# A change to a kernel

A Trainium2 kernel in raw Bass. Each change is traced through the code before it is run; then its result is given, and at the end why.

## The inputs

The reference program's inputs, by name, type and shape:

~~~text
x: float32 [4, 512, 256]
ctx_2048: float32 [4, 1601, 512]
mask_BxS2_if0: int32 [4, 1601]
L0_xattn_W_in: float32 [256, 256]
L0_xattn_b_in: float32 [256]
L0_xattn_g_res: float32 [256]
L0_xattn_g_init: float32 [512]
L0_ffn_gate_w: float32 [256, 8]
L0_ffn_w1: float32 [8, 256, 1024]
L0_ffn_w3: float32 [8, 256, 1024]
L0_ffn_w2: float32 [8, 1024, 256]
~~~

## The kernel

This version passes the check below. Parts that the changes do not touch are left out, as marked.

~~~python
import math
from contextlib import ExitStack
import numpy as np
import concourse.bass as bass
from concourse import mybir
P = 128
B, S, D = 4, 512, 256
S2, CD = 1601, 512
E, F = 8, 1024
T = B * S
TPB = S // P
PAIRS = TPB // 2
KD, KF = D // P, F // P
HALF = F // 2
# ... lines 15 to 17 left out
STEP_PAIRS = BLOCKS // 2
TABLE = 2 + 2 * STEP_PAIRS + 3
Q = 32
NQ = P // Q
# ... lines 22 to 24 left out
FIELDS = 11
OUT_INIT = 48
CH = -(-S2 // P)
FULL = S2 // CH
PIECES = 4
# ... lines 30 to 36 stand in the diff
    logp = np.float32(-EPS_LOGP)
    dt = np.float32(-np.log(-np.expm1(logp)))
    a, c = float(np.exp(-dt)), float(np.exp(logp))
    decay = [c * a ** k for k in range(P) if c * a ** k >= float(np.finfo(np.float32).tiny)]
    stack = ExitStack()
    with stack:
        def sb(name, shape, dtype, on=stack):
            return on.enter_context(nc.sbuf_tensor(name, shape, dtype))
# ... lines 45 to 50 stand in the diff
        tri = sb("tri", [P, P], f32)
        ones = sb("ones", [P, E], f32)
        tri_b, ones_b, ident_b = (sb(n, [P, P], bf16) for n in ("tri_b", "ones_b", "ident_b"))
        decayT = sb("decayT", [P, 2 * P], f32)
        iota_f = sb("iota_f", [P, P], f32)
        iota_b = sb("iota_b", [P, P], bf16)
        ids_f = sb("ids_f", [P, T // P + 1], f32)
# ... lines 58 to 69 left out
        raw_chunk = raw[:, :, :].rearrange("p s (m c) -> p (s m) c", m=3)
        with ExitStack() as early:
# ... lines 72 to 80 stand in the diff
        hmul = sb("hmul", [P, F], f32)
        dep, hp = (t[:, :].rearrange("p (j d) -> p j d", d=D) for t in (gact, hmul))
        with ExitStack() as early:
            sb("first_slot", [P, 2, RAW], f32, early)
            x_all = sb("x_all", [P, B * TPB, D], f32, early)
# ... lines 86 to 95 stand in the diff
        up_hi, up_lo = (split[:, :, n, 0:UP].rearrange("p s (m k f) -> p s m k f", m=2, k=KD) for n in range(2))
        split_chunk = split[:, :, :, :].rearrange("p s n (m c) -> p (s n m) c", m=3)
        dn_hi, dn_lo = (split[:, :, n, UP:RAW].rearrange("p s (k d) -> p s k d", k=KF) for n in range(2))
# ... lines 99 to 119 left out
        wts = sb("wts", [P, 2, B * TPB], f32)
# ... lines 121 to 123 left out
        rank = sb("rank", [P, 2, B * TPB], i32)
        rank_lo = sb("rank_lo", [P, 2, B * TPB], i32)
        rank_hi = sb("rank_hi", [P, 2, B * TPB], i32)
        rank_lof = sb("rank_lof", [P, 2, B * TPB], f32)
# ... lines 128 to 138 stand in the diff
            ln_f = sb("ln_f", [P, 4, B, CH], f32, early)
            keep = sb("keep", [P, 4 * NBC], f32, early)
            ln_s = sb("ln_s", [P, 4, B, CH], f32, early)
            ln_c = sb("ln_c", [P, 4, NBC], i32, early)
# ... lines 143 to 159 left out
        steps = sb("steps", [P, 4], f32)
        low = sb("low", [P, 4], f32)
        fields = sb("fields", [P, FIELDS], f32)
        weights = sb("weights", [P, FIELDS], f32)
        word = sb("word", [P, 1], f32)
        table = sb("table", [1, TABLE], i32)
# ... lines 166 to 171 stand in the diff
        xT_lo = sb("xT_lo", [P, 2, KD, P], f32r)
        yblk = sb("yblk", [P, 2, D], f32)
        iota_i = yblk[:, 0, 0:P].bitcast(i32)
        ids_i = yblk[:, 1, 0:T // P + 1].bitcast(i32)
        bank = [stack.enter_context(nc.psum_tensor(f"bank{n}", [P, HALF], f32)) for n in range(8)]
        pT, pH, pD = bank[0:2], bank[2:4], bank[4:6]
        p_logit = bank[7][:, 192:192 + TPB * E]
        p_rank = bank[6][:, 64:64 + TPB * E]
        p_total = bank[6][:, 128:128 + E]
# ... lines 181 to 188 stand in the diff
        p_hT = bank[4:6]
        p_xT = bank[6][:, 0:D]
        p_y = bank[7][:, 0:D]
        names = """lens_in small_in consts keep_ready bytes_ready iota_ready wT_ready scan_ready prefix_ready
            carry_step onehot_ready count_ready bmask_ready plugmm_ready plug_ready gw_ready pad_ready
            ids_ready base_step affine_step sq_ready st1_ready mv1_ready vin_ready rs_ready nb1_ready
            hn_ready tn_ready hnT_ready hp_ready depmm_ready dep_ready hmm_ready xd_ready x1_ready
# ... lines 196 to 207 stand in the diff
        dep_rows = [sem(f"dep_rows{b}") for b in range(B)]
# ... lines 209 to 214 stand in the diff
        def pair(t, n):
            return t[:, 2 * n:2 * n + 2, :].rearrange("p j d -> p (j d)")
        def raw_piece(eng, e, slot, signal, m, n):
            if m < 2:
                cols = slice((n & 1) * HALF, (n & 1) * HALF + HALF)
                rows = (w1, w3)[m][ds(e, 1)].rearrange("o (k p) n -> k p o n", p=P)[n >> 1][:, :, cols]
                eng.dma_start(raw_up[:, ds(slot, 1), m, n >> 1, cols], rows).then_inc(signal, 16)
            else:
                rows = w2[ds(e, 1)].rearrange("o (k b j) n -> b j (o k) n", b=NQ, j=Q)
                eng.dma_start(raw_dn[n:P:NQ, ds(slot, 1)], rows[n]).then_inc(signal, 16)
# ... lines 225 to 239 left out
        def settle(eng):
            eng.sem_inc(s[f"settled_{'pool' if eng is nc.gpsimd else 'sp'}"], 1)
# ... lines 242 to 251 left out
        def after(i, n):
            return not isinstance(i, int) or i >= n
# ... lines 254 to 270 left out
        def _(sp):
# ... lines 272 to 285 left out
            sp.dma_start(bin_[:, :], b_in.unsqueeze(0).broadcast_to([P, D])).then_inc(s["small_in"], 16)
            sp.dma_start(win[:, :, :], w_in.rearrange("(k p) n -> p k n", p=P)).then_inc(s["small_in"], 16)
            with nc.allow_non_contiguous_dma(reason="256 elements"):
                sp.dma_start(gres[:, :], g_res.rearrange("(k p) -> p k", p=P)).then_inc(s["small_in"], 16)
            sp.dma_start(gate[:, :, :], gate_w.rearrange("(k p) n -> p k n", p=P)).then_inc(s["small_in"], 16)
# ... lines 291 to 294 left out
            sp.wait_ge(s["pad_ready"], 1)
            sp.dma_start(z_dram[T:T + P, :], zeros[:, :]).then_inc(s["z_rows"], 16)
            def next_ctx(b):
                sp.wait_ge(s["hp_ready"], TPB * (b - 1))
                sp.wait_ge(s["sq_ready"], TPB * (b - 1))
                load_ctx(b)
            def dep_out(b):
                sp.wait_ge(s["dep_ready"], PAIRS * (b + 1))
                sp.dma_start(depool_dram[b].rearrange("(j p) d -> p j d", p=P), dep).then_inc(dep_rows[b], 16)
            def x1_out(b):
                sp.wait_ge(s["x1_ready"], PAIRS * (b + 1))
                sp.dma_start(out[b * S:(b + 1) * S, :].rearrange("(j p) d -> p j d", p=P),
                             x_all[:, b * TPB:(b + 1) * TPB, :]).then_inc(s["x1_rows"], 16)
            def z_rows_out(b):
                sp.wait_ge(s["z_ready"], TPB * (b + 1))
# ... lines 310 to 325 left out
            z_rows_out(1)
            x1_out(2)
# ... lines 328 to 333 stand in the diff
                    sp.wait_ge(s["swap_ready"], 2 * i + part + 1)
                    if after(i, 2):
                        settle(sp)
                        sp.wait_ge(swapped[q][part], 16 * half)
# ... lines 338 to 340 left out
                for part in range(2):
                    sp.wait_ge(parked[q][part], 16 * (half + 1))
                    if after(i, 2):
                        settle(sp)
                        sp.wait_ge(s[f"hT{part}lo_ready"], i - 1)
# ... lines 346 to 352 left out
            for q in range(2):
                for part in range(2):
                    sp.wait_ge(swapped[q][part], ((less_two + 3 - q) >> 1) * 16)
                    settle(sp)
        @block.gpsimd
        def _(pool):
            pool.memset(ident[:, :], 0.0).then_inc(s["affine_step"], 1)
# ... lines 360 to 376 left out
            def pad_out():
                pool.wait_ge(s["pad_ready"], 1)
                for a, n in ((0, P // 2), (P // 2, P // 4), (P * 3 // 4, P // 4)):
                    pool.dma_start(out[T + a:T + a + n, :], zeros[0:n, :]).then_inc(s["added_rows"], 16)
# ... lines 381 to 407 left out
            pow2(1)
            gather(3)
# ... lines 410 to 428 stand in the diff
                pool.indirect_dma_start(out[:, :], bass.IndirectOffsetOnAxis(ap=itok[:, q:q + 1], axis=0),
                                        yblk[:, q, :], None, compute_op=ALU.add).then_inc(s["added_rows"], 16)
# ... lines 431 to 436 left out
            less_two = blocks_less_two(pool)
            pool.wait_ge(s["table_ready"], 1)
# ... lines 439 to 444 stand in the diff
                        old = e.with_bounds(min_val=0, max_val=E - 3)
                        if n == 0:
                            pool.wait_ge(s["lo_ready"], old * 3 + m + 1)
                            settle(pool)
# ... lines 449 to 452 left out
            def step(i, q, half, word):
                e = expert(word)
                pool.wait_ge(s["xT_done"], i + 2)
                settle(pool)
# ... lines 457 to 462 stand in the diff
                if after(i, 2):
# ... lines 464 to 469 stand in the diff
            at_end(pool, less_two, drain)
            pool.wait_ge(s["added_rows"], OUT_INIT + 32 + less_two * 16)
            settle(pool)
# ... lines 473 to 476 left out
        def _(act):
# ... lines 478 to 508 left out
            def transposed_second(b):
                if b >= 1:
                    act.wait_ge(s["logit_mm"], b)
# ... lines 512 to 543 left out
            norm_second(3)
# ... lines 545 to 550 stand in the diff
                act.wait_ge(z_out[b], 16)
            def xT(i, q):
                act.wait_ge(s["xT_done"], i + 1)
                act.activation(xT_hi[:, q], p_xT, ACT.Copy).then_inc(s["xThi_ready"], 1)
            def hT(q, half, part):
                act.wait_ge(swapped[q][part], 16 * half)
# ... lines 557 to 559 left out
            def hT_last(i, q, part):
                act.wait_ge(s[f"th{part}_done"], 1)
                ks = slice(part * KF // 2, (part + 1) * KF // 2)
                act.activation(hT_hi[:, q, ks], p_hT[part][:, :], ACT.Copy)\
                   .then_inc(s["drainhi_ready"], 1)
            def silu(i, half):
# ... lines 566 to 575 stand in the diff
                xT(i + 1, 1 - q)
# ... lines 577 to 584 stand in the diff
                        act.wait_ge(s["y_done"], i - 1 + ((word >> LONE_BIT) & 1))
# ... lines 586 to 591 left out
                        split_hi(act, raw3, 1)
# ... lines 593 to 605 stand in the diff
            over_steps(act, step)
            at_end(act, less_two, drain)
        @block.vector
        def _(dve):
# ... lines 610 to 618 left out
            dve.tensor_copy(iota_f[:, :], iota_i).then_inc(s["iota_ready"], 1)
            dve.tensor_copy(ids_f[:, :], ids_i).then_inc(s["ids_ready"], 1)
            dve.wait_ge(s["iota_ready"], 1)
            dve.tensor_copy(iota_b[:, :], iota_f[:, :]).then_inc(s["iota_ready"], 1)
            dve.tensor_scalar(iota_m8[:, :], iota_f[:, 0:TPB], -8.0, None, ALU.add).then_inc(s["iota_ready"], 1)
            for n, value in enumerate((1, 1 << PREV_BIT, F_OWN, F_CHUNK, F_BOTH, F_LOAD1, F_LOAD3, F_LOAD2, F_RUN,
                                       1 << CHUNK_BIT, 1 << LONE_BIT)):
                dve.memset(weights[:, n:n + 1], float(value)).then_inc(s["bf16_ready"], 1)
# ... lines 627 to 635 stand in the diff
                dve.wait_ge(s["keep_ready"], 3)
# ... lines 637 to 667 left out
                dve.tensor_scalar(lowok, low, float(S), None, ALU.is_le).then_inc(s["carry_step"], 1)
                dve.tensor_scalar(lowneg, low, float(65536 + 1 - S), None, ALU.is_ge).then_inc(s["carry_step"], 1)
                dve.tensor_scalar(idx, low, float(S - 1), None, ALU.add).then_inc(s["carry_step"], 1)
                dve.wait_ge(s["carry_step"], n + 5)
                dve.scalar_tensor_tensor(ok0, high, 0.0, lowok, ALU.is_equal, ALU.mult).then_inc(s["carry_step"], 1)
# ... lines 673 to 768 left out
            def route(b):
# ... lines 770 to 784 left out
                dve.tensor_tensor(oh[:, :, tiles, :], iota_f[:, 0:E].unsqueeze(1).unsqueeze(1)
                                  .broadcast_to([P, 2, TPB, E]),
                                  topf[:, :, :].unsqueeze(3).broadcast_to([P, 2, TPB, E]),
                                  ALU.is_equal).then_inc(s["oh_ready"], 1)
# ... lines 789 to 791 left out
            def places(b):
                tiles = slice(b * TPB, (b + 1) * TPB)
                dve.wait_ge(s["egap_ready"], b + 1)
                dve.tensor_scalar(den[:, :], egap[:, :], 1.0, None, ALU.add).then_inc(s["den_ready"], 1)
                dve.wait_ge(s["den_ready"], b + 1)
                dve.reciprocal(wts[:, 0, tiles], den[:, :]).then_inc(s["wts_ready"], 1)
                dve.wait_ge(s["wts_ready"], 2 * b + 1)
                dve.tensor_tensor(wts[:, 1, tiles], egap[:, :], wts[:, 0, tiles], ALU.mult)\
                   .then_inc(s["wts_ready"], 1)
# ... lines 801 to 806 left out
                dve.tensor_tensor(base[:, :], base[:, :], p_total, ALU.add).then_inc(s["base_step"], 1)
# ... lines 808 to 813 left out
                dve.tensor_reduce(blk[:, :, tiles], posm[:, :, :, :], AX.X, ALU.add).then_inc(s["rank_ready"], 1)
# ... lines 815 to 822 left out
                dve.tensor_copy(rank_lof[:, :, tiles], rank_lo[:, :, tiles]).then_inc(s["rank_ready"], 1)
# ... lines 824 to 833 stand in the diff
                dve.wait_ge(s["wT_ready"], 1)
                for k in range(KD):
                    dve.tensor_scalar(win[:, k, :], p_win[:, k * D:(k + 1) * D], gres[:, k:k + 1], None, ALU.mult)\
# ... lines 837 to 878 left out
            count = [0]
            def tbl(ins):
                count[0] += 1
# ... lines 882 to 888 stand in the diff
            tbl(dve.tensor_tensor_scan(cum[:, :], ones[:, 0:E], nblk[:, :], 0.0, ALU.mult, ALU.add))
            tbl(dve.tensor_tensor(start[:, :], cum[:, :], nblk[:, :], ALU.subtract))
            dve.wait_ge(s["count_ready"], B)
            tbl(dve.tensor_tensor(startm, oh[:, :, :, :].rearrange("p r j e -> p (r j) e"),
                                  start[:, :].unsqueeze(1).broadcast_to([P, N_LIST, E]), ALU.mult))
            blk_v = blk[:, :, :].rearrange("p r j -> p (r j)")
# ... lines 895 to 930 stand in the diff
            dve.wait_ge(s["idx_step"], 3)
            dve.scalar_tensor_tensor(idx_all[:, :], number[:, :], -1.0, unused[:, :], ALU.add, ALU.add)\
               .then_inc(s["idx_ready"], 1)
            dve.wait_ge(s["idx_ready"], 1)
            dve.tensor_copy(gidx[:, :], idx_all[:, 0:2]).then_inc(s["gidx_ready"], 2)
            dve.tensor_scalar(blocks_i[:, :], cum[0:1, E - 1:E], -2.0, None, ALU.add).then_inc(s["blocks_ready"], 1)
            at = ids_f[:, 0:1]
            done, last_, done_blocks, done_before = (stepm[:, n, :] for n in range(4))
            dve.tensor_scalar(done, cum[:, :], at, None, ALU.is_lt).then_inc(s["fields_ready"], 1)
            dve.tensor_scalar(last_, cum[:, :], at, None, ALU.is_equal).then_inc(s["fields_ready"], 1)
            dve.scalar_tensor_tensor(done_blocks, cum[:, :], at, nblk[:, :], ALU.is_lt, ALU.mult)\
               .then_inc(s["fields_ready"], 1)
            dve.tensor_scalar(done_before, cum[:, :], -2.0, at, ALU.subtract, ALU.is_lt)\
               .then_inc(s["fields_ready"], 1)
            dve.wait_ge(s["fields_ready"], 4)
            dve.tensor_reduce(steps[:, :], stepm[:, :, :], AX.X, ALU.add).then_inc(s["fields_ready"], 1)
            dve.wait_ge(s["fields_ready"], 5)
# ... lines 948 to 951 left out
            dve.scalar_tensor_tensor(j_, at, 1.0, before_, ALU.subtract, ALU.subtract).then_inc(s["fields_ready"], 1)
            dve.tensor_scalar(f_e, e_, float(E - 1), None, ALU.min).then_inc(s["fields_ready"], 1)
            dve.tensor_scalar(f_before, e_before, float(E - 1), None, ALU.min).then_inc(s["fields_ready"], 1)
            dve.tensor_scalar(low2, e_, float(E - 2), None, ALU.is_le).then_inc(s["fields_ready"], 1)
            dve.tensor_scalar(low3, e_, float(E - 3), None, ALU.is_le).then_inc(s["fields_ready"], 1)
            dve.tensor_scalar(f_run, cum[:, E - 1:E], at, None, ALU.is_ge).then_inc(s["fields_ready"], 1)
            dve.tensor_scalar(f_lone, e_, e_before, 2.0, ALU.subtract, ALU.is_ge).then_inc(s["fields_ready"], 1)
            dve.wait_ge(s["fields_ready"], 12)
            dve.tensor_scalar(f_own, j_, 0.0, None, ALU.is_equal).then_inc(s["fields_ready"], 1)
            dve.scalar_tensor_tensor(f_load1, j_, 0.0, low3, ALU.is_equal, ALU.mult).then_inc(s["fields_ready"], 1)
            dve.tensor_scalar(f_m, j_, 2.0, None, ALU.is_equal).then_inc(s["fields_ready"], 1)
            dve.scalar_tensor_tensor(f_both, j_, 1.0, last_, ALU.is_le, ALU.mult).then_inc(s["fields_ready"], 1)
            dve.scalar_tensor_tensor(some_, j_, 1.0, last_, ALU.is_ge, ALU.max).then_inc(s["fields_ready"], 1)
            dve.scalar_tensor_tensor(f_chunk, j_, 2.0, low2, ALU.is_le, ALU.mult).then_inc(s["fields_ready"], 1)
            dve.scalar_tensor_tensor(only_, j_, 0.0, last_, ALU.is_equal, ALU.mult).then_inc(s["fields_ready"], 1)
            dve.wait_ge(s["fields_ready"], 19)
            dve.tensor_tensor(f_chunk, f_chunk, some_, ALU.mult).then_inc(s["fields_ready"], 1)
            dve.scalar_tensor_tensor(f_load3, j_, 1.0, only_, ALU.is_equal, ALU.add).then_inc(s["fields_ready"], 1)
            dve.scalar_tensor_tensor(f_load2, j_, 2.0, f_both, ALU.is_equal, ALU.add).then_inc(s["fields_ready"], 1)
            dve.wait_ge(s["fields_ready"], 22)
            dve.tensor_scalar(fields[:, 6:8], fields[:, 6:8], low3, None, ALU.mult).then_inc(s["fields_ready"], 1)
            dve.wait_ge(s["fields_ready"], 23)
            dve.tensor_tensor(fields[:, :], fields[:, :], weights[:, :], ALU.mult).then_inc(s["fields_ready"], 1)
            dve.wait_ge(s["fields_ready"], 24)
# ... lines 976 to 994 stand in the diff
                                  xT_hi[:, q].bitcast(f32).rearrange("p k t -> p (k t)"), ALU.subtract)\
                   .then_inc(s["xTlo_ready"], 1)
            def h(i, part):
                cols = slice(part * HALF, (part + 1) * HALF)
# ... lines 999 to 1001 left out
            def turn(i, q, half, part):
                dve.wait_ge(s[f"h{part}_done"], i + 1)
                if after(i, 2):
                    dve.wait_ge(parked[q][part], 16 * half)
# ... lines 1006 to 1020 left out
            def hT_last(i, q, part):
                dve.wait_ge(s["drainhi_ready"], part + 1)
                ks = slice(part * KF // 2, (part + 1) * KF // 2)
                dve.tensor_tensor(hT_lo[:, q, ks].rearrange("p k t -> p (k t)"), p_hT[part][:, :],
                                  hT_hi[:, q, ks].bitcast(f32).rearrange("p k t -> p (k t)"), ALU.subtract)\
                   .then_inc(s["drainlo_ready"], 1)
# ... lines 1027 to 1036 stand in the diff
                dve.wait_ge(s["hi_ready"], 2)
                dve.tensor_tensor(up_lo[:, 0, :, :, cols], raw_up[:, 0, :, :, cols],
                                  up_hi[:, 0, :, :, cols].bitcast(f32), ALU.subtract)\
                   .then_inc(s["lo_first"], 1)
            def step(i, q, half, word):
# ... lines 1042 to 1045 left out
                turn(i, q, half, 0)
                xT(i + 1, 1 - q)
# ... lines 1048 to 1059 stand in the diff
                with dve.If(word & F_CHUNK):
                    raw3 = ((e + 1) & 1) * 3
# ... lines 1062 to 1069 left out
                dve.wait_ge(z_out[b], 16)
            first_up(0)
# ... lines 1072 to 1079 stand in the diff
                hT(i - 1, 1 - q, 1)
                hT_last(i, q, 0)
# ... lines 1082 to 1088 left out
        def _(pe):
# ... lines 1090 to 1094 left out
            def boundaries(b):
                pe.wait_ge(s["onehot_ready"], b + 2)
                for k in range(CH):
                    mm = pe.matmul(p_count[:, b * TPB:(b + 1) * TPB], onehot_lo[:, b % 2, k, :],
                                   onehot_hi[:, b * CH + k, :], start=(k == 0), stop=(k == CH - 1))
                mm.then_inc(s["count_ready"], 1)
            def plugs():
                pe.wait_ge(s["bmask_ready"], 1)
                pe.wait_ge(s["bf16_ready"], 4 + FIELDS)
# ... lines 1104 to 1106 left out
                for j in range(TPB - 1):
                    more = TPB - 1 - j
                    mm = pe.matmul(p_plug.rearrange("p (b j) -> p b j", j=TPB)[:, :, j + 1:TPB], ones_b[:, :],
                                   bmask[:, :, j:j + 1].broadcast_to([P, B, more]),
                                   start=False, stop=(j == TPB - 2))
                mm.then_inc(s["plugmm_ready"], 1)
            def transposes(src, j, signal):
                for k in range(KD):
                    mm = pe.transpose(pT[j // 2][:, (j % 2) * D + k * P:(j % 2) * D + (k + 1) * P],
                                      src[:, j, k * P:(k + 1) * P], ident[:, :])
                mm.then_inc(signal, 1)
            def depool(b):
# ... lines 1119 to 1122 left out
                for j in range(TPB):
                    pe.wait_ge(s["hp_ready"], b * TPB + j + 1)
                    acc = pD[j // 2][:, (j % 2) * D:(j % 2 + 1) * D]
                    mm = pe.matmul(acc, decayT[:, 0:P], hp[:, j, :], start=True, stop=(j == 0))
                    if j:
                        mm = pe.matmul(acc, decayT[:, P:2 * P], hp[:, j - 1, :], start=False, stop=True)
# ... lines 1129 to 1137 left out
            def through_win(b):
# ... lines 1139 to 1142 left out
                for j in range(TPB):
                    pe.wait_ge(s["hnT_ready"], b * PAIRS + j // 2 + 1)
                    for k in range(KD):
                        mm = pe.matmul(pH[j // 2][:, (j % 2) * D:(j % 2 + 1) * D],
                                       hnT[b % 2][:, j, k * P:(k + 1) * P], win[:, k, :],
                                       start=(k == 0), stop=(k == KD - 1))
                    mm.then_inc(s["hmm_ready"], 1)
# ... lines 1150 to 1156 left out
            def logits_of(b):
                if b >= 1:
                    pe.wait_ge(s["logit_ready"], b)
                for j in range(TPB):
                    pe.wait_ge(s["zT_ready"], b * PAIRS + j // 2 + 1)
                    for k in range(KD):
                        mm = pe.matmul(p_logit[:, j * E:(j + 1) * E], zT[:, j, k * P:(k + 1) * P], gate[:, k, :],
                                       start=(k == 0), stop=(k == KD - 1))
                mm.then_inc(s["logit_mm"], 1)
            def ranks(b):
# ... lines 1167 to 1170 left out
                for j in range(TPB - 1):
                    more = TPB - 1 - j
                    pe.matmul(p_rank.rearrange("p (j e) -> p j e", e=E)[:, j + 1:TPB, :], ones_b[:, :],
                              picked[:, j:j + 1, :].broadcast_to([P, more, E]), start=False, stop=(j == TPB - 2))
# ... lines 1175 to 1185 stand in the diff
            pe.wait_ge(s["small_in"], 16 * 5)
            for k in range(KD):
                for m in range(KD):
                    mm = pe.transpose(p_win[:, k * D + m * P:k * D + (m + 1) * P], win[:, m, k * P:(k + 1) * P],
                                      ident[:, :])
            mm.then_inc(s["wT_ready"], 1)
# ... lines 1192 to 1215 left out
            router(3)
            ranks(2)
# ... lines 1218 to 1225 stand in the diff
                for n, (xp, wp) in enumerate(((x_hi, w_hi), (x_hi, w_lo), (x_lo, w_hi))):
                    for out_, w_ in zip(acc, wp):
                        mm = pe.matmul(out_, xp, w_, start=start and n == 0, stop=stop and n == 2)
                return mm
            def xT(i, q, half):
                pe.wait_ge(blk_in[q], 16 * (half + 1))
                for k in range(KD):
                    mm = pe.transpose(p_xT[:, k * P:(k + 1) * P], xblk[:, q, k * P:(k + 1) * P], ident[:, :])
                mm.then_inc(s["xT_done"], 1)
            def up(slot, q, part):
# ... lines 1236 to 1238 left out
                for k in range(KD):
                    mm = three((p_gate[part][:, :], p_lin[part][:, :]), xT_hi[:, q, k, :], xT_lo[:, q, k, :],
                               weights(up_hi, k), weights(up_lo, k), k == 0, k == KD - 1)
                mm.then_inc(s[f"up{part}_done"], 1)
            def hT_last(part):
                pe.wait_ge(s["drainperm_ready"], part + 1)
                for k in range(KF // 2):
                    f0 = (part * KF // 2 + k) * P
                    mm = pe.transpose(p_hT[part][:, k * P:(k + 1) * P], gact[:, f0:f0 + P], ident[:, :])
                mm.then_inc(s[f"th{part}_done"], 1)
            def down(i, q, e, slot, ready, counts):
                pe.wait_ge(ready[0], counts[0])
                pe.wait_ge(s["y_ready"], i + 2)
                pe.wait_ge(s["lo_ready"], e * 3 + 3)
                for k in range(KF):
# ... lines 1254 to 1256 left out
                    mm = three((p_y,), hT_hi[:, q, k, :], hT_lo[:, q, k, :], w_hi, w_lo, k == 0, k == KF - 1)
                mm.then_inc(s["y_done"], 1)
            swapped_lo = s["hT0lo_ready"], s["hT1lo_ready"]
            def step(i, q, half, word):
# ... lines 1261 to 1268 left out
                xT(i + 1, 1 - q, half + q)
                if after(i, 1):
                    pe.wait_ge(s["h1_done"], i)
# ... lines 1272 to 1279 stand in the diff
                hT_last(0)
                hT_last(1)
# ... lines 1282 to 1284 left out
            pe.sem_inc(s["y_done"], 1)
# ... lines 1286 to 1307 left out
~~~

## The check

Each version is built for the chip and then run in the instruction-level simulator with its race detector on. The run must end, and the outputs must be finite and agree with the reference within bounds. A version can fail by a data race, a semaphore race, a deadlock, NaN or inf, wrong values, a read of memory that it has not written, or a refusal by the build. The simulator fills memory that was never written with NaN and refuses most reads of bytes that still belong to an earlier tile.

## Change 1, to the kernel above

~~~diff
--- before.py
+++ after.py
@@ -30,7 +30,7 @@
 RAW_SEM = 16 * 3 * PIECES
 KH = KF // 2
 def build(nc, x, ctx, lens, w_in, b_in, g_res, g_init, gate_w, w1, w3, w2, out):
-    f32, f32r, bf16 = mybir.dt.float32, mybir.dt.float32r, mybir.dt.bfloat16
+    f32, f32r, bf16, f16 = mybir.dt.float32, mybir.dt.float32r, mybir.dt.bfloat16, mybir.dt.float16
     i32, u8, u32 = mybir.dt.int32, mybir.dt.uint8, mybir.dt.uint32
     ALU, ACT, AX = mybir.AluOpType, mybir.ActivationFunctionType, mybir.AxisListType
     ds = bass.ds
@@ -45,6 +45,7 @@
         def sem(name):
             return stack.enter_context(nc.semaphore(name))
         z_dram = nc.dram_tensor("z_rows", (T + P, D), f32, kind="Internal").ap()
+        w_dram = nc.dram_tensor("w_rows", (2 * T, 1), f32, kind="Internal").ap()
         swap_dram = nc.dram_tensor("swap_rows", (2, 2, P, HALF), f32, kind="Internal").ap()
         depool_dram = [nc.dram_tensor(f"depool_rows{b}", (S, D), f32, kind="Internal").ap() for b in range(B)]
         ident = sb("ident", [P, P], f32)
@@ -72,9 +73,6 @@
             batch = sb("batch", [P, 4, TPB, D], f32, early)
             hn, hnT, zT = batch[:, 0], [batch[:, 1], batch[:, 2]], batch[:, 3]
             N_LIST = 2 * B * TPB
-            lists = batch[:, :, :, :].rearrange("p n j d -> p (n j d)").bitcast(bf16)
-            hi_idx, hi_w = (lists[:, a:a + N_LIST * v * TABLE].rearrange("p (n v c) -> p n v c", v=v, c=TABLE)
-                            for a, v in ((0, 2), (N_LIST * 2 * TABLE, 3)))
         hT = sb("hT", [P, 2, 2, KF, P], f32r)
         hT_hi, hT_lo = hT[:, 0], hT[:, 1]
         gact = sb("gact", [P, F], f32)
@@ -86,10 +84,10 @@
             ctx_sb = sb("ctx_sb", [P, 2, TPB, CD], f32, early)
             z = sb("z", [P, 2, TPB, D], f32, early)
             onehot_lo = sb("onehot_lo", [P, 2, CH, P], bf16, early)
-            lo_hot = ctx_sb[:, :, :, :].rearrange("p q j d -> p (q j d)")[:, 0:N_LIST * P // 2].bitcast(bf16)\
+            lo_hot = ctx_sb[:, :, :, :].rearrange("p q j d -> p (q j d)")[:, 0:N_LIST * P // 2].bitcast(f16)\
                 .rearrange("p (n c) -> p n c", c=P)
             early_rows = onehot_lo[:, :, :, :].rearrange("p q k t -> p (q k t)")
-            hi_eq = early_rows[:, 0:N_LIST * TABLE].rearrange("p (n c) -> p n c", c=TABLE)
+            hi_eq = early_rows[:, 0:N_LIST * TABLE].bitcast(f16).rearrange("p (n c) -> p n c", c=TABLE)
             startm = early_rows[:, N_LIST * TABLE:N_LIST * (TABLE + 2 * E)].bitcast(f32)\
                 .rearrange("p (n e) -> p n e", e=E)
         split = sb("split", [P, 2, 2, RAW], f32r)
@@ -128,11 +126,11 @@
         blk = sb("blk", [P, 2, B * TPB], f32)
         number = sb("number", [P, TABLE], f32)
         unused = sb("unused", [P, TABLE], f32)
-        tiles_b = sb("tiles_b", [P, 2 * B * TPB], bf16)
-        w_parts = sb("w_parts", [P, 3, 2 * B * TPB], bf16)
-        w_rest = sb("w_rest", [P, 2, 2 * B * TPB], f32)
+        second_choice = sb("second_choice", [P, TABLE], f32)
+        minus_ids = sb("minus_ids", [P, T // P + 1], f32)
+        w_turned = sb("w_turned", [2 * B * TPB, P], f32)
         idx_all = sb("idx_all", [P, TABLE], i32)
-        w_all = sb("w_all", [P, TABLE], f32)
+        widx_all = sb("widx_all", [P, TABLE], i32)
         NBC = B * CH
         with ExitStack() as early:
             ln_i = sb("ln_i", [P, B, CH], i32, early)
@@ -166,6 +164,7 @@
         blocks_i = sb("blocks_i", [1, 1], i32)
         gidx = sb("gidx", [P, 2], i32)
         wtok = sb("wtok", [P, 2], f32)
+        widx = sb("widx", [P, 2], i32)
         itok = sb("itok", [P, 2], i32)
         xblk = sb("xblk", [P, 2, D], f32)
         xT_hi = sb("xT_hi", [P, 2, KD, P], f32r)
@@ -181,8 +180,8 @@
         p_prefix = bank[7][:, 0:4 * B]
         p_count = bank[7][:, 64:64 + B * TPB]
         p_plug = bank[7][:, 128:128 + B * TPB]
-        p_idx = bank[7][:, 256:256 + 2 * TABLE]
-        p_w = bank[5][:, 0:3 * TABLE]
+        p_idx = bank[7][:, 256:256 + TABLE]
+        p_wT = bank[5][0:2 * B * TPB, 0:P]
         p_word = bank[4][0:1, 0:TABLE]
         p_win = bank[2]
         p_gate, p_lin = [bank[0], bank[2]], [bank[1], bank[3]]
@@ -196,12 +195,12 @@
             st2_ready mv2_ready vin2_ready rs2_ready nb2_ready z_ready tz_ready zT_ready logit_mm
             logit_ready top_ready topi_ready topf_ready gap_ready egap_ready den_ready
             wts_ready oh_ready picked_ready rank_mm posf_ready posm_ready rank_ready
-            lohot_ready hi_step tile_step part_step list_mm idx_step fields_ready word_ready word_mm
+            lohot_ready hi_step wturn_mm wturn_ready w_rows list_mm idx_step fields_ready word_ready word_mm
             blocks_ready bf16_ready idx_ready z_rows tbl_step table_ready
             raw_first raw_ready hi_ready lo_first lo_ready x1_rows added_rows
             up0_done up1_done silu0_done silu1_done h0_done h1_done th0_done th1_done
             swap_ready hT0hi_ready hT0lo_ready hT1hi_ready hT1lo_ready drainperm_ready drainhi_ready drainlo_ready xT_done xThi_ready xTlo_ready
-            gidx_ready meta_ready y_done y_ready settled_pool settled_sp""".split()
+            gidx_ready widx_ready meta_ready y_done y_ready settled_pool settled_sp""".split()
         s = {n: sem(n) for n in names}
         x_in = [sem(f"x_in{b}") for b in range(B)]
         ctx_in = [sem(f"ctx_in{b}") for b in range(B)]
@@ -209,6 +208,7 @@
         dg_in = [sem(f"dg_in{b}") for b in range(B)]
         z_out = [sem(f"z_out{b}") for b in range(B)]
         blk_in = [sem(f"blk_in{q}") for q in range(2)]
+        wtok_in = [sem(f"wtok_in{q}") for q in range(2)]
         parked = [[sem(f"parked{q}_{part}") for part in range(2)] for q in range(2)]
         swapped = [[sem(f"swapped{q}_{part}") for part in range(2)] for q in range(2)]
         block = stack.enter_context(nc.Block(no_gpsimd_drain=True))
@@ -328,6 +328,8 @@
             z_rows_out(2)
             x1_out(3)
             z_rows_out(3)
+            sp.wait_ge(s["wturn_ready"], 1)
+            sp.dma_start(w_dram.rearrange("(n p) o -> n (p o)", p=P), w_turned[:, :]).then_inc(s["w_rows"], 16)
             sp.wait_ge(s["table_ready"], 1)
             def exchange(i, q, half):
                 for part in range(2):
@@ -410,19 +412,20 @@
             pow2(2)
             pow2(3)
             raw_load(pool, 1, 1, s["raw_ready"])
-            pool.wait_ge(s["hi_step"], 1)
-            pool.wait_ge(s["bf16_ready"], 6 + FIELDS)
-            half = slice(0, B * TPB)
-            pool.tensor_tensor(hi_idx[:, half, 1, :], hi_eq[:, half, :],
-                               tiles_b[:, half].unsqueeze(2).broadcast_to([P, B * TPB, TABLE]), ALU.mult)\
-                .then_inc(s["tile_step"], 1)
             def block_rows(i, q):
                 pool.wait_ge(s["gidx_ready"], i + 1)
                 settle(pool)
                 pool.indirect_dma_start(xblk[:, q, :], None, z_dram[:, :],
                                         bass.IndirectOffsetOnAxis(ap=gidx[:, q:q + 1], axis=0))\
                     .then_inc(blk_in[q], 16)
+            def weights_in(i, q):
+                pool.wait_ge(s["widx_ready"], i + 1)
+                settle(pool)
+                pool.indirect_dma_start(wtok[:, q:q + 1], None, w_dram[:, :],
+                                        bass.IndirectOffsetOnAxis(ap=widx[:, q:q + 1], axis=0))\
+                    .then_inc(wtok_in[q], 16)
             def add_rows(i, q):
+                pool.wait_ge(s["meta_ready"], i + 1)
                 pool.wait_ge(s["y_ready"], i + 3)
                 pool.wait_ge(s["added_rows"], OUT_INIT + 16 * i)
                 settle(pool)
@@ -439,6 +442,7 @@
             pool.wait_ge(s["xT_done"], 1)
             block_rows(2, 0)
             pool.wait_ge(s["x1_rows"], 16 * B)
+            pool.wait_ge(s["w_rows"], 16)
             def load_piece(e, word, n):
                 for flag, m in ((F_LOAD1, 0), (F_LOAD3, 1), (F_LOAD2, 2)):
                     with pool.If(word & flag):
@@ -457,6 +461,8 @@
                 load_piece(e, word, 0)
                 block_rows(i + 3, 1 - q)
                 load_piece(e, word, 1)
+                if after(i, 1):
+                    weights_in(i - 1, 1 - q)
                 pool.wait_ge(s["h1_done"], i + 1)
                 settle(pool)
                 load_piece(e, word, 2)
@@ -464,6 +470,7 @@
                     add_rows(i - 2, q)
                 load_piece(e, word, 3)
             def drain(i, q):
+                weights_in(i, q)
                 add_rows(i - 1, 1 - q)
                 add_rows(i, q)
             over_steps(pool, step)
@@ -545,6 +552,8 @@
             exp_gap(2)
             transposed_second(3)
             exp_gap(3)
+            act.wait_ge(s["wturn_mm"], 1)
+            act.activation(w_turned[:, :], p_wT, ACT.Copy).then_inc(s["wturn_ready"], 1)
             act.wait_ge(s["table_ready"], 1)
             act.wait_ge(s["x1_rows"], 16 * B)
             for b in range(B):
@@ -566,10 +575,10 @@
                 act.wait_ge(s[f"up{half}_done"], i + 1)
                 act.activation(gact[:, half * HALF:(half + 1) * HALF], p_gate[half][:, :], ACT.Silu)\
                    .then_inc(s[f"silu{half}_done"], 1)
-            def y(i, q):
+            def y(i, q, count):
                 act.wait_ge(s["y_done"], i + 2)
                 act.wait_ge(s["added_rows"], OUT_INIT + 16 * (i - 1))
-                act.wait_ge(s["meta_ready"], i + 1)
+                act.wait_ge(wtok_in[q], 16 * count)
                 act.activation(yblk[:, q, :], p_y, ACT.Copy, scale=wtok[:, q:q + 1]).then_inc(s["y_ready"], 1)
             def step(i, q, half, word):
                 silu(i, 0)
@@ -577,8 +586,6 @@
                 if after(i, 2):
                     hT(q, half, 1)
                 silu(i, 1)
-                if not after(i, 1):
-                    act.wait_ge(s["list_mm"], 2)
                 e = expert(word)
                 with act.If(word & F_OWN):
                     if after(i, 2):
@@ -593,13 +600,13 @@
                 if after(i, 1):
                     hT(1 - q, half + q, 0)
                 if after(i, 2):
-                    y(i - 2, q)
+                    y(i - 2, q, half)
             def drain(i, q):
                 hT(1 - q, (i + 1) >> 1, 1)
                 hT_last(i, q, 0)
                 hT_last(i, q, 1)
-                y(i - 1, 1 - q)
-                y(i, q)
+                y(i - 1, 1 - q, (i + 1) >> 1)
+                y(i, q, (i + 2) >> 1)
             act.sem_inc(s["y_ready"], 2)
             less_two = blocks_less_two(act)
             xT(0, 0)
@@ -627,9 +634,8 @@
             dve.wait_ge(s["consts"], 2)
             dve.tensor_copy(tri_b[:, :], tri[:, :]).then_inc(s["bf16_ready"], 1)
             dve.tensor_copy(ident_b[:, :], ident[:, :]).then_inc(s["bf16_ready"], 1)
-            for r in range(2):
-                dve.tensor_copy(tiles_b[:, r * B * TPB:(r + 1) * B * TPB], iota_f[:, 0:B * TPB])\
-                   .then_inc(s["bf16_ready"], 1)
+            dve.wait_ge(s["ids_ready"], 1)
+            dve.tensor_scalar(minus_ids[:, :], ids_f[:, :], -1.0, None, ALU.mult).then_inc(s["ids_ready"], 1)
             low, high, lowok, lowneg, ok0, ok1, ok, hif = (ln_v[:, n_, :] for n_ in range(8))
             def lengths():
                 dve.wait_ge(s["lens_in"], 32)
@@ -824,10 +830,11 @@
             def place_rows(b):
                 tiles = slice(b * TPB, (b + 1) * TPB)
                 dve.wait_ge(s["rank_ready"], 5 * (b + 1))
-                for r in range(2):
+                dve.wait_ge(s["ids_ready"], 2)
+                for r, number_of in enumerate((ids_f, minus_ids)):
                     for j in range(b * TPB, (b + 1) * TPB):
                         ins = dve.tensor_scalar(lo_hot[:, r * B * TPB + j, :], iota_b[:, :], rank_lof[:, r, j:j + 1],
-                                                None, ALU.is_equal)
+                                                number_of[:, j:j + 1], ALU.is_equal, ALU.mult)
                     ins.then_inc(s["lohot_ready"], 1)
             def scale_win():
                 dve.wait_ge(s["small_in"], 16 * 5)
@@ -882,7 +889,7 @@
                 ins.then_inc(s["tbl_step"], 1)
                 dve.wait_ge(s["tbl_step"], count[0])
             dve.wait_ge(s["base_step"], 1 + B)
-            dve.wait_ge(s["bf16_ready"], 6 + FIELDS)
+            dve.wait_ge(s["bf16_ready"], 4 + FIELDS)
             tbl(dve.tensor_scalar(n_i[:, :], base[:, :], float(P - 1), None, ALU.add))
             tbl(dve.tensor_scalar(n_i[:, :], n_i[:, :], 7, None, ALU.logical_shift_right))
             tbl(dve.tensor_scalar(nblk[:, :], n_i[:, :], 1.0, None, ALU.max))
@@ -895,36 +902,16 @@
             tbl(dve.tensor_reduce(blk_v, startm, AX.X, ALU.add))
             tbl(dve.tensor_tensor(blk_v, blk_v, rank_hi[:, :, :].rearrange("p r j -> p (r j)"), ALU.add))
             place_rows(3)
-            dve.wait_ge(s["logit_mm"], B)
-            dve.wait_ge(s["ids_ready"], 1)
             halves = [slice(r * B * TPB, (r + 1) * B * TPB) for r in range(2)]
             full3 = [P, B * TPB, TABLE]
             for r, half in enumerate(halves):
                 dve.tensor_tensor(hi_eq[:, half, :], iota_f[:, 0:TABLE].unsqueeze(1).broadcast_to(full3),
                                   blk[:, r, :].unsqueeze(2).broadcast_to(full3), ALU.is_equal)\
                    .then_inc(s["hi_step"], 1)
-                dve.wait_ge(s["hi_step"], 2 * r + 1)
-                dve.tensor_scalar(hi_idx[:, half, 0, :], hi_eq[:, half, :], ids_f[:, 0:1], None, ALU.mult)\
-                   .then_inc(s["hi_step"], 1)
-                if r == 1:
-                    dve.tensor_tensor(hi_idx[:, half, 1, :], hi_eq[:, half, :],
-                                      tiles_b[:, half].unsqueeze(2).broadcast_to(full3), ALU.mult)\
-                       .then_inc(s["hi_step"], 1)
-            wts_v = wts[:, :, :].rearrange("p r j -> p (r j)")
-            rests = (wts_v, w_rest[:, 0, :], w_rest[:, 1, :])
-            for n in range(3):
-                if n:
-                    dve.wait_ge(s["part_step"], 2 * n)
-                dve.tensor_copy(w_parts[:, n, :], rests[n]).then_inc(s["part_step"], 1)
-                if n < 2:
-                    dve.wait_ge(s["part_step"], 2 * n + 1)
-                    dve.tensor_tensor(rests[n + 1], rests[n], w_parts[:, n, :], ALU.subtract)\
-                       .then_inc(s["part_step"], 1)
             dve.wait_ge(s["list_mm"], 1)
-            dve.tensor_copy(number[:, :], p_idx[:, 0:TABLE]).then_inc(s["idx_step"], 1)
-            dve.wait_ge(s["idx_step"], 1)
-            dve.scalar_tensor_tensor(number[:, :], p_idx[:, TABLE:2 * TABLE], float(P), number[:, :],
-                                     ALU.mult, ALU.add).then_inc(s["idx_step"], 1)
+            dve.tensor_scalar(second_choice[:, :], p_idx, 0.0, float(T), ALU.is_lt, ALU.mult)\
+               .then_inc(s["idx_step"], 1)
+            dve.scalar_tensor_tensor(number[:, :], p_idx, -1.0, p_idx, ALU.mult, ALU.max).then_inc(s["idx_step"], 1)
             dve.wait_ge(s["idx_step"], 2)
             dve.scalar_tensor_tensor(unused[:, :], number[:, :], 0.0, ids_f[:, B * TPB:B * TPB + 1]
                                      .broadcast_to([P, TABLE]), ALU.is_equal, ALU.mult).then_inc(s["idx_step"], 1)
@@ -976,19 +963,11 @@
             dve.tensor_reduce(word[:, :], fields[:, :], AX.X, ALU.add).then_inc(s["word_ready"], 1)
             dve.wait_ge(s["word_mm"], 1)
             dve.tensor_copy(table[:, :], p_word).then_inc(s["table_ready"], 1)
-            def weight_rows(r):
-                dve.wait_ge(s["part_step"], 5)
-                for n in range(3):
-                    dve.tensor_tensor(hi_w[:, halves[r], n, :], hi_eq[:, halves[r], :],
-                                      w_parts[:, n, halves[r]].unsqueeze(2).broadcast_to(full3), ALU.mult)\
-                       .then_inc(s["hi_step"], 1)
-            def weights_out():
-                dve.wait_ge(s["list_mm"], 2)
-                dve.tensor_copy(w_all[:, :], p_w[:, 2 * TABLE:3 * TABLE]).then_inc(s["idx_ready"], 1)
-                for n in (1, 0):
-                    dve.wait_ge(s["idx_ready"], 3 - n)
-                    dve.tensor_tensor(w_all[:, :], w_all[:, :], p_w[:, n * TABLE:(n + 1) * TABLE], ALU.add)\
-                       .then_inc(s["idx_ready"], 1)
+            def weight_places():
+                dve.tensor_scalar(number[:, :], number[:, :], 1.0, -1.0, ALU.max, ALU.add).then_inc(s["idx_step"], 1)
+                dve.wait_ge(s["idx_step"], 4)
+                dve.tensor_tensor(widx_all[:, :], number[:, :], second_choice[:, :], ALU.add)\
+                   .then_inc(s["idx_step"], 1)
             def xT(i, q):
                 dve.wait_ge(s["xThi_ready"], i + 1)
                 dve.tensor_tensor(xT_lo[:, q].rearrange("p k t -> p (k t)"), p_xT,
@@ -1027,10 +1006,12 @@
             def next_index(i, q, half):
                 dve.wait_ge(blk_in[q], 16 * half)
                 dve.tensor_copy(gidx[:, q:q + 1], idx_all[:, ds(i, 1)]).then_inc(s["gidx_ready"], 1)
+            def weight_index(i, q, half):
+                if after(i, 2):
+                    dve.wait_ge(wtok_in[q], 16 * half)
+                dve.tensor_copy(widx[:, q:q + 1], widx_all[:, ds(i, 1)]).then_inc(s["widx_ready"], 1)
             def meta(i, q):
-                dve.wait_ge(s["idx_ready"], 4)
                 dve.wait_ge(s["added_rows"], OUT_INIT + 16 * (i - 1))
-                dve.tensor_copy(wtok[:, q:q + 1], w_all[:, ds(i, 1)])
                 dve.tensor_copy(itok[:, q:q + 1], idx_all[:, ds(i, 1)]).then_inc(s["meta_ready"], 1)
             def first_up(part):
                 cols = slice(part * HALF, (part + 1) * HALF)
@@ -1048,12 +1029,11 @@
                 if after(i, 2):
                     hT(i - 2, q, 1)
                 next_index(i + 3, 1 - q, half + q + 1)
+                weight_index(i, q, half)
                 h(i, 1)
                 turn(i, q, half, 1)
                 if after(i, 2):
                     meta(i - 2, q)
-                if not after(i, 1):
-                    weights_out()
                 e = expert(word)
                 with dve.If(word & F_OWN):
                     split_lo(dve, e, (e & 1) * 3, 2)
@@ -1072,8 +1052,8 @@
             xT(0, 0)
             next_index(2, 0, 1)
             first_up(1)
-            weight_rows(0)
-            weight_rows(1)
+            weight_places()
+            dve.wait_ge(s["idx_step"], 5)
             def drain(i, q):
                 perm_last(i, 0)
                 perm_last(i, 1)
@@ -1175,11 +1155,15 @@
                 for j in range(TPB):
                     mm = pe.matmul(p_total, ones_b[:, :], picked[:, j, :], start=(j == 0), stop=(j == TPB - 1))
                 mm.then_inc(s["rank_mm"], 1)
-            def lists(acc, rows, steps):
+            def weights_turned():
+                pe.wait_ge(s["wts_ready"], 2 * B)
+                pe.matmul(p_wT, wts[:, :, :].rearrange("p r j -> p (r j)"), ident[:, :], start=True, stop=True)\
+                  .then_inc(s["wturn_mm"], 1)
+            def lists():
                 for r in range(2):
-                    pe.wait_ge(s["hi_step"], steps[r])
+                    pe.wait_ge(s["hi_step"], r + 1)
                     for n in range(r * B * TPB, (r + 1) * B * TPB):
-                        mm = pe.matmul(acc, lo_hot[:, n, :], rows[:, n].rearrange("p v c -> p (v c)"),
+                        mm = pe.matmul(p_idx, lo_hot[:, n, :], hi_eq[:, n, :],
                                        start=(n == 0), stop=(n == N_LIST - 1))
                 mm.then_inc(s["list_mm"], 1)
             prefix()
@@ -1218,8 +1202,8 @@
             logits_of(3)
             ranks(3)
             pe.wait_ge(s["lohot_ready"], 2 * B)
-            pe.wait_ge(s["tile_step"], 1)
-            lists(p_idx, hi_idx, (2, 5))
+            weights_turned()
+            lists()
             pe.wait_ge(s["word_ready"], 1)
             pe.matmul(p_word, word[:, :], ident[:, 0:TABLE], start=True, stop=True).then_inc(s["word_mm"], 1)
             def three(acc, x_hi, x_lo, w_hi, w_lo, start, stop):
@@ -1272,8 +1256,6 @@
                 else:
                     pe.wait_ge(s["lo_first"], 2)
                 up(slot, q, 1)
-                if not after(i, 1):
-                    lists(p_w, hi_w, (8, 11))
                 if after(i, 2):
                     down(i - 2, q, expert_before(word), (word >> PREV_BIT) & 1, swapped_lo, (i - 1, i - 1))
             def drain(i, q):
~~~

### Trace

1. The hunks in the diff's order.
- Aliases: adds `f16`. DRAM: adds `w_dram` (4096, 1).
- `batch`: the views `lists`, `hi_idx`, `hi_w` go. `lo_hot` (over `ctx_sb`) and `hi_eq` (over `onehot_lo`) become f16.
- SBUF: `tiles_b`, `w_parts`, `w_rest`, `w_all` go; `second_choice`, `minus_ids`, `w_turned` [32, 128], `widx_all`, `widx` come.
- PSUM: `p_idx` shrinks to TABLE columns of bank 7; `p_w` becomes `p_wT`, 32 partitions of bank 5.
- Semaphores: `tile_step`, `part_step` go; `wturn_mm`, `wturn_ready`, `w_rows`, `widx_ready`, `wtok_in[2]` come.
- SP stores `w_turned`. Pool loses the `hi_idx` multiply, gains `weights_in`, a `w_rows` wait and a `meta_ready` wait.
- ACT copies `p_wT`; `y` waits on `wtok_in`; the `list_mm` 2 wait goes.
- DVE: `minus_ids`, two-scalar `place_rows`, `bf16_ready` target 4 + FIELDS, new decoding of `p_idx`, `weight_places`, `weight_index`, a shorter `meta`.
- PE: `weights_turned`, one `lists()`, no second list in step 0.

2. Encoding. The old code multiplied by `ids_f[:, 0:1]` and added 128 times the tile, and later subtracts 1, so column j of `ids_f` should hold p + 1 + 128j; its fill stands in left-out lines. For j = 15, p = 127 that is 2048. An f16 holds integers through 2048 exactly, so neither sign rounds. `rank_lof` and `ids_f` are both f32, which meets the Trainium skill's VectorE page rule that two [P, 1] scalars share a dtype. Both matmul operands are f16, and each list slot gets at most one nonzero term. This closes.

3. Semaphore totals on DVE. Two `tiles_b` copies vanish, so 6 + FIELDS falls to 4 + FIELDS, which is the new target. `ids_ready` goes 1, then 2; `place_rows` waits for 2. `hi_step` is 1 and 2, and `lists` waits for `r + 1`. `idx_step`: decoding gives 2, `unused` gives 3, `weight_places` gives 4 and 5, and the wait for 5 stands before the steps. Counts close.

4. Does dropping `dve.wait_ge(s["logit_mm"], B)` expose a buffer? It guarded `zT` inside `batch`, which the lists no longer touch. `hi_eq` lies over `onehot_lo`, whose PE readers are finished at the retained `count_ready` B wait. `startm` begins at N_LIST * TABLE, after `hi_eq`; f16 and bf16 have equal width. No overlap.

5. Does dropping ACT's `list_mm` 2 wait let `split` overwrite list operands? The single list is complete when DVE passes `dve.wait_ge(s["list_mm"], 1)`, long before `table_ready`, and ACT waits for `table_ready` before its steps. Closed.

6. Transposed weights. `wts` viewed as [P, 32] is lhsT, `ident` is rhs, so the output is [32, 128], matching `p_wT`. PE first waits for `wts_ready` 2B. Bank 5 also held `pD[1]`; the last batch's z values follow from the depooled rows, so reaching its logits implies that bank's readers finished, though the printed lines show that chain only partly. ACT then copies to `w_turned`, SP waits for `wturn_ready`, and Pool waits for `w_rows` 16 before any weight gather. Row n = r*16 + j at column p lands at r*2048 + j*128 + p. The intended index, token plus T for a second choice, is the same address.

7. Gather ring. DVE `weight_index(0)` and `(1)` need no wait; step 2 waits for `wtok_in[0]` 16, gather 0, issued in Pool step 1. Pool step 1 does not need DVE step 2 before that issue. At i = 7, q = 1, half = 3, the wait is 48, met by gathers 1, 3, 5. Overwriting `wtok[q]` by gather j occurs in Pool step j + 1, after `add_rows(j-2)` in step j waited for `y_ready` j + 1, which is `y(j-2)`. ACT step i waits 16 * half for gather i - 2: at i = 2 that is 16. In drain, gather i-1 has count (i+1)>>1 and gather i has (i+2)>>1, and Pool drain issues gather i first. No cycle and no ambiguous wait appears.

8. `itok`. ACT no longer waits for `meta_ready`, but ACT reads only `wtok`. Pool reads `itok` in `add_rows` after the new `meta_ready` i + 1 wait. DVE rewrites it after `added_rows` OUT_INIT + 16*(i-1), so the scatter of i - 2 is complete. Closed.

9. Unused slots. `number` = 0 gives `max 1`, minus 1, index 0, in bounds. The gathered weight is nonzero where it used to be zero, but those slots gather z rows from T on, stored from `zeros`, so y is zero and goes to pad rows. The in-place rewrite of `number` follows the `idx_step` 3 and `idx_ready` 1 waits, so its readers are done.

10. Operand legality of the decoding. `dve.tensor_scalar(second_choice[:, :], p_idx, 0.0, float(T), ...)` has one PSUM input: legal. The next is `dve.scalar_tensor_tensor(number[:, :], p_idx, -1.0, p_idx, ALU.mult, ALU.max)`. Here in0 is `p_idx` and in1 is `p_idx`, both tensors in bank 7. The removed line took `p_idx` and the SBUF tensor `number`, hence one PSUM input. The Trainium skill's PSUM page says a VectorE instruction may take at most one tensor input from PSUM; given two, the chip reads the second as zeros without an error. The exceptions there are pointer scalars and match pairs, neither of which applies.

11. Consequence. With the second read as zero, a first choice p_idx = 5 gives max(-5, 0) = 0 instead of 5, and would be taken as unused; a second choice -5 gives 5. All first-choice tokens would lose their contribution. A build that enforces the operand rule stops before that. Whether the builder does so is not stated, since the skill's "no error" speaks of the chip.

12. Other new operands: `w_turned` starts at partition 0 and is read by ACT from PSUM; Pool touches no PSUM; `widx` is i32. SBUF changes by 964 added minus about 700 removed bytes per partition, small.

13. Weighing. Synchronization and counts close; the riskiest new ring is `wtok`, closed by `add_rows` waiting for `y_ready`. The remaining fault is certain on every schedule: two PSUM tensor inputs in one VectorE instruction. It is met first as a refused operand, or, if let through and modelled, as wrong token numbers. The forecast is refusal, with doubt about whether the rule is enforced.

Verdict before the run: the build refuses it (chance of passing: 35 in 100).

### Result

The version was refused by the build.

~~~text
AssertionError: scalar_tensor_tensor: in0 and in1 cannot both be in PSUM; an instruction reads at most one non-scalar input from PSUM (copy one to SBUF first)
  line 1287, in kernel: build(nc, *args)
  line 615, in build: @block.vector
  line 914, in _: dve.scalar_tensor_tensor(number[:, :], p_idx, -1.0, p_idx, ALU.mult, ALU.max).then_inc(s["idx_step"], 1)
~~~

## Trying a fix

Step 10 found this fault. The message's `in0` and `in1` are the two `p_idx` operands of line 914, both views of `bank[7]`. A repair can put one copy of `p_idx` in SBUF, landed before the maximum; `number` is free there, and `tbl` supplies the wait.

~~~diff
--- before.py
+++ after.py
@@ -912,5 +912,7 @@
             dve.tensor_scalar(second_choice[:, :], p_idx, 0.0, float(T), ALU.is_lt, ALU.mult)\
                .then_inc(s["idx_step"], 1)
-            dve.scalar_tensor_tensor(number[:, :], p_idx, -1.0, p_idx, ALU.mult, ALU.max).then_inc(s["idx_step"], 1)
+            tbl(dve.tensor_copy(number[:, :], p_idx))
+            dve.scalar_tensor_tensor(number[:, :], p_idx, -1.0, number[:, :], ALU.mult, ALU.max)\
+               .then_inc(s["idx_step"], 1)
             dve.wait_ge(s["idx_step"], 2)
             dve.scalar_tensor_tensor(unused[:, :], number[:, :], 0.0, ids_f[:, B * TPB:B * TPB + 1]
~~~

The maximum now reads one PSUM tensor and one SBUF tensor, and `tbl` waits for the copy before `number` is rewritten in place. `idx_step` keeps its counts of 2, 3, 4 and 5, and no buffer is added. The extra `tbl_step` increment follows all earlier ones in order. What remains is a second fault hidden by the build stop, most likely in the one-element weight gather or the reuse of bank 5; neither shows one in the printed lines. Chance of passing: 80 in 100.

The patched version passed the check.

The run confirms that the patched version builds and passes the check; it was not run on a chip. The patch cures the fault for the check: the maximum takes its second tensor from SBUF, and the copy's wait is needed order. It costs one more Vector instruction and one wait, and no part of the change is given up. The printed lines show no other place with two PSUM inputs.

## Why change 1 failed

One Vector instruction may take at most one non-scalar input from PSUM. The builder's assertion states this, and the Trainium skill's PSUM page gives the same limit for VectorE. The removed decoding kept to it: it first copied the low half of the list to `number`, and its `scalar_tensor_tensor` then read one tensor from PSUM and one from SBUF.

On a chip. The build refuses this version, so no program exists and nothing reaches a chip.

The trace in hindsight. The forecast was right, and by the real cause; step 10 decided it. One clause of step 12 is false: `w_turned` is an SBUF tensor that ACT writes, and what ACT reads from PSUM is `p_wT`; nothing in the forecast rests on it. Step 12's "964 added minus about 700 removed bytes" fits only `TABLE` = 47: the printed shapes give 8·TABLE + 588 added and 4·TABLE + 512 removed, and `BLOCKS` is left out, so those figures rest on an unseen value. Steps 2 and 6 also lean on left-out lines, the `ids_f` fill and the bank 5 chain, as they say. The message settles whether the builder enforces the rule, left open in steps 11 and 13. Step 11's wrong token numbers were not run. The patched version keeps the f16 encoding, the weight gather ring and the `itok` ordering, and passed.

To carry over. When a rewrite changes the operands of a Vector instruction that reads PSUM, count its non-scalar PSUM inputs: at most one is allowed, and one view named twice, as in an absolute value by `ALU.mult` and `ALU.max`, counts as two. If one goes through SBUF first, recount the increments and waits behind it.
